# A change to a kernel

A Trainium2 kernel in raw Bass. Each change is traced through the code before it is run; then its result is given, and at the end why.

## The inputs

The reference program's inputs, by name, type and shape:

~~~text
x: float32 [8, 512, 256]
ctx_1024: float32 [8, 512, 256]
mask_1x1xSxS2_bk0: bool [1, 1, 512, 512]
L0_attn_Wq_down: float32 [256, 1024]
L0_attn_Wk_down: float32 [256, 1024]
L0_attn_Wv_down: float32 [256, 1024]
L0_attn_Wq_up_c: float32 [64, 8]
L0_attn_Wq_up_e: float32 [64, 8]
L0_attn_Wk_up_c: float32 [64, 8]
L0_attn_Wk_up_e: float32 [64, 8]
L0_attn_Wv_up: float32 [64, 16]
L0_attn_Wc: float32 [256, 256]
L0_xattn_w_q: float32 [256, 256]
L0_xattn_b_q: float32 [256]
L0_xattn_w_k: float32 [256, 256]
L0_xattn_b_k: float32 [256]
L0_xattn_w_v: float32 [256, 256]
L0_xattn_b_v: float32 [256]
L0_xattn_w_o: float32 [256, 256]
L0_xattn_b_o: float32 [256]
L0_ffn_router_w: float32 [256, 8]
L0_ffn_router_b: float32 [8]
L0_ffn_w1: float32 [8, 256, 1024]
L0_ffn_b1: float32 [8, 1024]
L0_ffn_w2: float32 [8, 1024, 256]
L0_ffn_b2: float32 [8, 256]
~~~

## The kernel

This version passes the check below. Parts that the changes do not touch are left out, as marked.

~~~python
import concourse.bass as bass
from concourse import mybir
from contextlib import ExitStack
F32 = mybir.dt.float32
F32R = mybir.dt.float32r
BF16 = mybir.dt.bfloat16
I32 = mybir.dt.int32
U8 = mybir.dt.uint8
ALU = mybir.AluOpType
ACT = mybir.ActivationFunctionType
AX = mybir.AxisListType
P = 128
B, S, C = 8, 512, 256
H, DH = 16, 16
LAT = 64
TT = S // P
KT = C // P
GROUPS, GH = 4, 4
PAIRS = H // 2
TURNS = 2 * B
NG = TURNS * GROUPS
SPAN = 16 * GROUPS
# ... lines 23 to 28 left out
BIG = float(2 ** 30)
EPS = 1e-5
E_N, DFF, CAP = 8, 1024, 512
NT = B * TT
# ... lines 33 to 36 left out
M_KINDS = ("xt", "qk", "v", "mt", "og", "ot", "y", "xt3", "lg", "bo")
def is_cross(t):
    return t >= B
def turned_by_vector(s):
    return s[0] == "qk" and s[1] == 0 and s[3] == 1
def pooled(s):
    return s[0] == "qk" and (not is_cross(s[1]) or s[2] == 0) and not turned_by_vector(s)
# ... lines 44 to 50 stand in the diff
    at = {}
    def put(u, *step):
        at.setdefault(u, []).append(step)
    for g in range(NG):
        for kt in range(TT):
# ... lines 56 to 60 left out
    for g in range(NG):
# ... lines 62 to 64 left out
        put(16 * g - 7, "shift", g)
        if not is_cross(g // GROUPS):
            for kt in range(TT):
                put(16 * g + 4 * kt + 5, "tri", g, kt)
        put(16 * (g + 1) + 15, "og", g)
# ... lines 70 to 82 stand in the diff
            put(far + (65, 66, 75, 76)[i], "stack", t, i // 2, i % 2)
        put(near + 11, "v", t, 0)
        put(near + 15, "v", t, 1)
        put(own + 50, "resload", t)
        put(after + 3, "ot", t, 0)
# ... lines 88 to 91 left out
        if is_cross(t):
            put(far + (40 if t == B else 20), "split", t)
            put(far - SPAN + 46 if t > B else far + 30, "cload", t)
            put(own + 58, "bias", t)
            put(after + 33, "ln3", t)
            put(after + 45, "table", t)
            put(after + 47, "xt3", t, 0)
            put(after + 51, "xt3", t, 1)
# ... lines 100 to 111 left out
    for u in list(at):
        for s in at[u]:
            if s[0] in M_KINDS and second_reader(s):
                put(u + (0 if s[0] == "xt" and s[1] < 2 else 2), "rest", *s)
    return [s for u in sorted(at) for s in sorted(at[u], key=lambda s: ORDER.get(s[0], len(ORDER)))]
def ordinals(steps, of):
    place = {}
    for s in steps:
        if of(s):
            place[s] = len(place)
    return place
STEPS = program()
M = ordinals(STEPS, lambda s: s[0] in M_KINDS)
BY_M = sorted(M, key=M.get)
HI = ordinals(STEPS, high_first)
FREED = ordinals([s[1:] if s[0] == "rest" else s for s in STEPS if not (s[0] in M_KINDS and second_reader(s))],
                 lambda s: s[0] in M_KINDS and not by_scalar(s))
PO = ordinals(STEPS, pooled)
def attention(nc, x_in, x1, x_out, table, dram, ident, identb, logits):
    ctx = ExitStack()
    with ctx:
        def sb(n, shape, dt):
            return ctx.enter_context(nc.sbuf_tensor(n, shape, dt))
        def sem(n):
            return ctx.enter_context(nc.semaphore(n))
# ... lines 137 to 140 left out
        xin = sb("xin", [P, TT, C], F32)
        xres = sb("xres", [P, TT, C], F32)
        xn = sb("xn", [P, TT, C], F32)
        stats = sb("stats", [P, 2, TT, 6], F32)
        mv = sb("mv", [P, 2, TT, 2], F32)
        lnw = sb("lnw", [P, 2, 4, TT], F32)
# ... lines 147 to 216 left out
        pool_prep = sem("pool_prep")
# ... lines 218 to 227 left out
        pool_chain = sem("pool_chain")
        dve_chain = sem("dve_chain")
        xn_ready = sem("xn_ready")
# ... lines 231 to 234 left out
        m_ready = sem("m_ready")
# ... lines 236 to 246 left out
        pv_done = sem("pv_done")
# ... lines 248 to 277 left out
        def _(sp):
            def xload(t):
                if t > 0:
                    sp.wait_ge(xn_ready, t)
                if is_cross(t):
                    sp.wait_ge(stored, 16 * (t - B + 1))
                sp.dma_start(xin[:, :, :], x_v[t // B][t % B]).then_inc(x_loaded, 16)
# ... lines 285 to 301 left out
            for s in STEPS:
# ... lines 303 to 305 left out
                elif kind == "stack":
                    t, side, r = s[1:]
                    qk = ("qk", t, side, r)
# ... lines 309 to 316 left out
                    elif pooled(qk):
                        sp.wait_ge(q_pool, PO[qk] + 1)
# ... lines 319 to 348 left out
                elif kind == "table":
                    t = s[1]
                    sp.wait_ge(xn3_ready, t - B + 1)
                    sp.dma_start(x_v[3][t - B][:, :, 0:C], xn[:, :, :]).then_inc(rows_stored, 16)
# ... lines 353 to 373 left out
                elif kind == "key":
# ... lines 375 to 377 left out
                    for r in range(2):
                        row = 64 * r + KEY_ROW
                        sp.dma_start(kst[row:row + 1, buf, :, :].bitcast(F32),
                                     key_dram.unsqueeze(1).to_broadcast([1, PAIRS, S])).then_inc(key_row, 16)
# ... lines 382 to 384 left out
        def _(pool):
# ... lines 386 to 389 left out
            nc.gpsimd.memset(tri[:, :], 0.0).then_inc(pool_prep, 1)
            pool.wait_ge(pool_prep, 1)
            nc.gpsimd.affine_select(out=tri[:, S - P:S], in_=tri[:, S - P:S], compare_op=ALU.is_ge, fill=-BIG, base=0,
                                    pattern=[[-1, P]], channel_multiplier=1).then_inc(pool_prep, 1)
            chain = [0]
            def link(ins):
                chain[0] += 1
                ins.then_inc(pool_chain, 1)
                pool.wait_ge(pool_chain, chain[0])
            def deviation(i):
                v, y, a = (lnw[:, i, k, :] for k in range(3))
                link(nc.gpsimd.tensor_scalar(out=v, in0=mv[:, i, :, 1], scalar1=1.0, scalar2=EPS, op0=ALU.mult, op1=ALU.add))
                link(nc.gpsimd.tensor_tensor(out=y, in0=v, in1=half_neg[:, :], op=ALU.pow))
                link(nc.gpsimd.tensor_tensor(out=a, in0=y, in1=y, op=ALU.mult))
                link(nc.gpsimd.tensor_tensor(out=a, in0=a, in1=v, op=ALU.mult))
                link(nc.gpsimd.tensor_scalar(out=a, in0=a, scalar1=-0.5, scalar2=1.5, op0=ALU.mult, op1=ALU.add))
                link(nc.gpsimd.tensor_tensor(out=y, in0=y, in1=a, op=ALU.mult))
            def normalize(x, i, done):
                for t in range(TT):
                    last = nc.gpsimd.tensor_scalar(out=xn[:, t, :], in0=x[:, t, :], scalar1=mv[:, i, t, 0:1],
                                                   scalar2=lnw[:, i, 1, t:t + 1], op0=ALU.subtract, op1=ALU.mult)
                last.then_inc(done, 1)
            def split(hi, lo, src, done):
                link(nc.gpsimd.tensor_scalar(out=hi, in0=src, scalar1=1.0, scalar2=0.0, op0=ALU.mult, op1=ALU.add))
                nc.gpsimd.tensor_tensor(out=lo, in0=src, in1=hi.bitcast(F32), op=ALU.subtract).then_inc(done, 1)
            def run(steps):
                for s in steps:
                    kind = s[0]
# ... lines 418 to 424 stand in the diff
                        if t - 4 >= B:
                            pool.wait_ge(m_ready, M[("xt3", t - 4, 1)] + 1)
                            pool.wait_ge(rows_stored, 16 * (t - 4 - B + 1))
                        normalize(xin, 0, xn_ready)
                    elif kind == "ln3":
# ... lines 430 to 432 left out
                        pool.wait_ge(m_ready, M[("xt", ahead, 1)] + 1)
                        if t > B:
                            pool.wait_ge(m_ready, M[("xt3", t - 1, 1)] + 1)
# ... lines 436 to 441 left out
                    elif kind == "rotate" and pooled(("qk",) + s[1:]):
                        s = ("qk",) + s[1:]
                        t, side, r = s[1:]
                        if is_cross(t):
                            pool.wait_ge(h_done, HI[s] + 1)
                            link(nc.gpsimd.tensor_tensor(out=rope[:, r, :], in0=rope[:, r, :], in1=some_key[:, :], op=ALU.mult))
                        else:
                            evicted(pool, s)
                            src, turn = (rope_of(s)[:, i, :] for i in range(2))
                            link(nc.gpsimd.tensor_tensor(out=turn, in0=turn, in1=sinb, op=ALU.mult))
                            link(nc.gpsimd.tensor_tensor(out=src, in0=src, in1=turn, op=ALU.add))
                    elif kind == "split_qk" and pooled(("qk",) + s[1:]):
# ... lines 454 to 456 left out
                        src = rope[:, r, :] if is_cross(t) else rope_of(("qk",) + s[1:])[:, 0, :]
                        split(qk_h[:, side, r, :], qk_l[:, side, r, :], src, q_pool)
                    elif kind == "tri":
# ... lines 460 to 462 left out
                        nc.gpsimd.affine_select(out=own, in_=own, compare_op=ALU.is_ge, fill=0.0, base=0,
                                                pattern=[[0, GH], [1, P]], channel_multiplier=-1).then_inc(tri_done, 1)
                    elif kind == "split":
                        t = s[1]
                        pool.wait_ge(c_loaded, 16 * (t - B + 1))
                        if t > B:
                            pool.wait_ge(m_ready, M[("v", t - 1, 1)] + 1)
                        split(ct_h[:, :, :], ct_l[:, :, :], craw[:, :, :], ct_split)
                    elif kind == "wsplit":
                        i = s[1]
                        used = (("qk", B - 1, 1, 1), ("v", B - 1, 1), ("y", B - 1, 1))[i]
                        pool.wait_ge(w_raw, (32, 48, 64)[i])
                        pool.wait_ge(m_ready, M[used] + 1)
                        if i == 0:
                            for side in range(2):
                                link(nc.gpsimd.tensor_scalar(out=wqk[:, 0, side, :, :], in0=craw[:, side, :].rearrange("p (a c) -> p a c", a=KT),
                                                             scalar1=1.0, scalar2=0.0, op0=ALU.mult, op1=ALU.add))
                                last = nc.gpsimd.tensor_tensor(out=wqk[:, 1, side, :, :], in0=craw[:, side, :].rearrange("p (a c) -> p a c", a=KT),
                                                               in1=wqk[:, 0, side, :, :].bitcast(F32), op=ALU.subtract)
# ... lines 482 to 495 left out
            nc.gpsimd.memset(vals[:, :, :, :].rearrange("p a b c -> p (a b c)"), 1.0).then_inc(pool_prep, 1)
# ... lines 497 to 500 left out
        def _(pe):
# ... lines 502 to 528 left out
            def run(steps, masked):
                for s in steps:
# ... lines 531 to 535 left out
                    if kind == "pv":
# ... lines 537 to 552 left out
                        if kt == TT - 1 and j == GH - 1:
                            last.then_inc(pv_done, 1)
# ... lines 555 to 595 left out
                    elif kind in ("xt", "xt3"):
                        t, k = s[1:]
                        if kind == "xt":
                            pe.wait_ge(xn_ready, t + 1)
# ... lines 600 to 604 left out
                        for tt in range(TT):
                            if kind == "xt3" and t == TURNS - 1 and k == 0:
                                if tt < TT - 1:
                                    pe.wait_ge(xn3_last, tt + 1)
# ... lines 609 to 631 left out
                    elif kind == "v":
# ... lines 633 to 638 left out
                        for i in range(2):
                            tt = 2 * s[2] + i
# ... lines 641 to 661 left out
                    elif kind == "y":
# ... lines 663 to 668 left out
                        for i in range(2):
                            tt = 2 * s[2] + i
                            last = three(bank[:, i * C:(i + 1) * C], lambda p, k: wo[:, p, k, :], slice(0, C),
                                         ot_h, ot_l, slice(tt * P, (tt + 1) * P), True)
                    if kind in M_KINDS:
                        last.then_inc(m_ready, 1)
# ... lines 675 to 700 left out
            with pe.If(varies == 0):
                run(STEPS[turn:], False)
            with pe.If(varies != 0):
                for s in STEPS[turn:]:
                    run([s], s[0] in ("st", "p1") and is_cross(s[1] // GROUPS))
        @block.scalar
        def _(act):
            def clear(buf):
                for rows, value, done in ((kst, zero, kst_zero), (qst, unit, qst_ones)):
                    for half in range(2):
                        nc.scalar.activation(rows[:, buf, 4 * half:4 * half + 4, :], value[:, :].unsqueeze(2).to_broadcast([P, 4, S]),
# ... lines 712 to 727 left out
            first = STEPS.index(("xt", 0, 1)) + 1
            scores = STEPS.index(("st", 0, 0, 0))
            def step(s):
                kind = s[0]
                if kind == "st":
# ... lines 733 to 735 left out
                    nc.scalar.activation(probs[:, kt, j, 0:n], ps_st[:, i % 2, 0:n], ACT.Exp,
                                         scale=float(DH) ** -0.5).then_inc(exp_done, 1)
                elif kind == "pv" and s[2:] == (TT - 1, GH - 1):
                    g = s[1]
                    act.wait_ge(pv_done, g + 1)
                    if g > 0:
                        act.wait_ge(m_ready, M[("og", g - 1)] + 1)
                    nc.scalar.activation(oraw[:, :], ps_o[:, :], ACT.Copy).then_inc(o_raw, 1)
                elif high_first(s):
                    bank = m_bank(s)
                    act.wait_ge(m_ready, M[s] + 1)
                    if kind == "xt":
# ... lines 748 to 750 left out
                    elif kind == "xt3":
                        t, k = s[1:]
                        if t > B:
                            act.wait_ge(m_ready, M[("lg", t - 1, 1)] + 1)
                        elif k == 0:
                            act.wait_ge(m_ready, M[("bo",)] + 1)
                            act.wait_ge(w_ready, 3)
# ... lines 758 to 764 stand in the diff
                        last.then_inc(h_done, 1)
                    elif kind == "qk" and s[2] == 0:
                        t, side, r = s[1:]
                        act.wait_ge(q_pool, PO[s] - 1)
                        nc.scalar.activation(rope[:, r, :], bank, ACT.Identity, bias=bqk[:, side, r:r + 1]).then_inc(h_done, 1)
                    else:
                        t, side, r = s[1:]
                        act.wait_ge(stacked, 16 * STACK_DMAS * t)
                        nc.scalar.activation(qk_h[:, side, r, :], bank, ACT.Identity, bias=bqk[:, side, r:r + 1]).then_inc(h_done, 1)
            for s in STEPS[:first]:
# ... lines 775 to 780 left out
            for s in STEPS[first:scores]:
# ... lines 782 to 786 left out
            for k in range(KT):
                last = nc.scalar.activation(bv_wide[:, k, :], half_neg[:, 0:1].to_broadcast([P, P]), ACT.Identity, bias=bv[:, k:k + 1], scale=0.0)
            last.then_inc(bv_spread, 1)
            for s in STEPS[scores:]:
                step(s)
        @block.vector
        def _(dve):
            chain = [0]
            def link(ins):
                chain[0] += 1
                ins.then_inc(dve_chain, 1)
                dve.wait_ge(dve_chain, chain[0])
# ... lines 799 to 804 left out
            def run(steps):
                for s in steps:
                    kind = s[0]
                    if kind in ("ln", "ln3"):
                        t = s[1]
                        i = 0 if kind == "ln" else 1
                        src, done = ((xin, stats_ready), (xres, stats3_ready))[i]
                        if kind == "ln":
                            dve.wait_ge(x_loaded, 16 * (t + 1))
                            if t > 0:
                                dve.wait_ge(xn_ready, t)
# ... lines 816 to 819 left out
                        for tt in range(TT):
                            last = nc.vector.bn_stats(stats[:, i, tt, :], src[:, tt, :])
                        link(last)
                        for tt in range(TT):
                            last = nc.vector.bn_aggr(mv[:, i, tt, :], stats[:, i, tt, :])
                        last.then_inc(done, 1)
                        if kind == "ln3" and t == TURNS - 1:
                            dve.wait_ge(last_deviation, 1)
                            for tt in range(TT):
                                nc.vector.tensor_scalar(out=xn[:, tt, :], in0=xres[:, tt, :], scalar1=mv[:, 1, tt, 0:1],
                                                        scalar2=lnw[:, 1, 1, tt:tt + 1], op0=ALU.subtract, op1=ALU.mult
                                                        ).then_inc(xn3_last if tt < TT - 1 else xn3_ready, 1)
                    elif kind == "p1":
# ... lines 833 to 837 left out
                        if i == 0:
                            dve.wait_ge(pool_prep, 3)
                        if n == 0 and g >= 2:
                            dve.wait_ge(m_ready, M[("mt", g - 2)] + 1)
                        bank = ps_p1[:, i % 3, 0:keys]
                        if is_cross(g // GROUPS):
                            nc.vector.tensor_reduce(mx[:, g % 2, at:at + 1], bank, AX.X, ALU.max).then_inc(max_done, 1)
                        else:
# ... lines 846 to 851 stand in the diff
                    elif kind not in M_KINDS or high_first(s):
                        continue
                    bank = m_bank(s)
                    dve.wait_ge(m_ready, M[s] + 1)
                    if high_first(s):
                        dve.wait_ge(h_done, HI[s] + 1)
                    if kind in ("xt", "ot"):
                        hi, lo = (xt_h, xt_l) if kind == "xt" else (ot_h, ot_l)
                        nc.vector.tensor_tensor(out=lo[:, s[2], :], in0=bank, in1=hi[:, s[2], :].bitcast(F32),
                                                op=ALU.subtract).then_inc(m_free, 1)
                    elif kind == "qk":
                        t, side, r = s[1:]
                        if turned_by_vector(s):
# ... lines 865 to 868 left out
                            nc.vector.tensor_tensor(out=a, in0=bank, in1=cosb, op=ALU.mult)
# ... lines 870 to 872 left out
                            link(nc.vector.tensor_tensor(out=b, in0=b, in1=sinb, op=ALU.mult))
                            link(nc.vector.tensor_tensor(out=a, in0=a, in1=b, op=ALU.add))
                            link(nc.vector.tensor_copy(qk_h[:, side, r, :], a))
                            nc.vector.tensor_tensor(out=qk_l[:, side, r, :], in0=a, in1=qk_h[:, side, r, :].bitcast(F32),
                                                    op=ALU.subtract).then_inc(q_vector, 1)
                            dve.wait_ge(q_vector, side + 1)
                        elif not is_cross(t):
# ... lines 880 to 884 left out
                            nc.vector.tensor_tensor(out=a, in0=bank, in1=cosb, op=ALU.mult)
                            nc.vector.stream_shuffle(b, bank, [i ^ 8 for i in range(32)]).then_inc(m_free, 1)
                        else:
                            nc.vector.scalar_tensor_tensor(out=qk_l[:, side, r, :], in0=bank, scalar=bqk[:, side, r:r + 1],
                                                           in1=qk_h[:, side, r, :].bitcast(F32), op0=ALU.add,
# ... lines 890 to 897 stand in the diff
                            out = vals[:, t % 2, 2 * s[2] + i, 0:H * VW].rearrange("p (h e) -> p h e", e=VW)[:, :, 0:DH]
                            src = bank[:, i * C:(i + 1) * C].rearrange("p (h d) -> p h d", h=H)
                            last = nc.vector.tensor_copy(out, src)
                        last.then_inc(m_free, 1)
                    elif kind == "bo":
                        nc.vector.tensor_tensor(out=bo[:, :], in0=bank[:, 0:C], in1=bo[:, :], op=ALU.add).then_inc(m_free, 1)
                    elif kind == "lg":
                        at = (s[1] - B) * TT + 2 * s[2]
                        nc.vector.tensor_tensor(out=logits[:, at:at + 2, :], in0=bank[:, 0:2 * E_N].rearrange("p (t e) -> p t e", e=E_N),
                                                in1=rb[:, :].unsqueeze(1).to_broadcast([P, 2, E_N]), op=ALU.add).then_inc(m_free, 1)
                    elif kind == "mt":
                        if s[1] > 0:
                            dve.wait_ge(shifted, 32 * s[1])
                        nc.vector.tensor_scalar(out=shift[:, :], in0=bank[0:16, 0:P], scalar1=-1.0, scalar2=None,
                                                op0=ALU.mult).then_inc(m_free, 1)
                    elif kind == "og":
# ... lines 914 to 918 left out
                        nc.vector.tensor_tensor(
                            out=ocomp[:, :, (g % GROUPS) * GH * DH:(g % GROUPS + 1) * GH * DH].rearrange("p q (j d) -> p q j d", d=DH),
                            in0=bank.rearrange("p (q j d) -> p q j d", q=TT, d=32)[:, :, :, 0:DH],
                            in1=rec[:, g % 2, :].rearrange("p (q j) -> p q j", q=TT).unsqueeze(3).to_broadcast([P, TT, GH, DH]),
                            op=ALU.mult).then_inc(m_free, 1)
                    elif kind == "y":
                        t = s[1]
                        if is_cross(t):
                            dve.wait_ge(res_bias, t - B + 1)
                        else:
                            dve.wait_ge(xres_loaded, 16 * (t + 1))
# ... lines 930 to 936 stand in the diff
                    last = nc.vector.tensor_tensor(out=head_order(wqk[:, 1, i, ct, :]), in0=head_from(turned[i][:, ct * C:(ct + 1) * C]),
                                                   in1=head_order(wqk[:, 0, i, ct, :]).bitcast(F32), op=ALU.subtract)
                last.then_inc(prep_lo, 1)
            first = STEPS.index(("ln", 0)) + 1
            second = STEPS.index(("rest", "xt", 0, 1)) + 1
            third = STEPS.index(("qk", 0, 1, 1)) + 1
            fourth = STEPS.index(("rest", "xt", 1, 1)) + 1
            nc.vector.memset(ones, 1.0)
            run(STEPS[:first])
            dve.wait_ge(mask_loaded, 16)
            mask_link(nc.vector.tensor_scalar(out=mask_ones, in0=mask_u8, scalar1=1.0, scalar2=None, op0=ALU.mult))
            mask_link(nc.vector.tensor_scalar(out=lower_t[:, :, :], in0=mask_u8, scalar1=BIG, scalar2=-BIG, op0=ALU.mult, op1=ALU.add))
# ... lines 949 to 952 left out
            mask_link(nc.vector.tensor_tensor(out=differs, in0=keepers, in1=keep_all, op=ALU.subtract), False)
            dve.wait_ge(mask_mm, 2)
            mask_link(nc.vector.tensor_reduce(vary_sum, ps_m[:, 1, 0:TT], AX.X, ALU.add))
            nc.vector.tensor_scalar(out=vary[0:1, 0:1], in0=vary_sum[0:1, 0:1], scalar1=0.0, scalar2=None, op0=ALU.is_gt)
            mask_link(nc.vector.tensor_scalar(out=alike, in0=vary_sum, scalar1=0.0, scalar2=None, op0=ALU.is_equal))
            mask_link(nc.vector.tensor_tensor(out=key_cols, in0=keepers.unsqueeze(2).to_broadcast([P, TT, P]),
                                              in1=alike.unsqueeze(2).to_broadcast([P, TT, P]), op=ALU.mult), False)
            low_qk(0)
            low_qk(1)
            run(STEPS[first:second])
# ... lines 963 to 972 stand in the diff
            dve.wait_ge(mask_mm, 3)
            mask_link(nc.vector.tensor_copy(key_mask, ps_o[0:1, :]), False)
            run(STEPS[fourth:])
def mixture(nc, out, table, logits, dram, ident, identb):
    ctx = ExitStack()
    with ctx:
        def sb(n, shape, dt):
            return ctx.enter_context(nc.sbuf_tensor(f"moe_{n}", shape, dt))
        def sem(n):
            return ctx.enter_context(nc.semaphore(f"moe_{n}"))
# ... lines 983 to 997 stand in the diff
        begins = sb("begins", [P, 2, 2], F32)
        need = sb("need", [P, 1], F32)
        up_above = sb("up_above", [P, 2, P], F32)
        up_tied = sb("up_tied", [P, 2, P], F32)
        picked = sb("picked", [P, 2, P], F32)
        rank = sb("rank", [P, 2, P], F32)
        place = sb("place", [P, E_N, NT], I32)
        place_hi = sb("place_hi", [P, E_N, NT], I32)
        place_lo = sb("place_lo", [P, E_N, NT], I32)
        one = sb("one", [P, P], F32)
        before = sb("before", [P, P], BF16)
        own_row = sb("own_row", [P, E_N], BF16)
        same = sb("same", [P, P], BF16)
# ... lines 1011 to 1013 left out
        iota = sb("iota", [P, HI], I32)
        tile_no = sb("tile_no", [P, NT], I32)
        part_no = sb("part_no", [P, 1], F32)
        part_i = sb("part_i", [P, 1], I32)
        hot_hi = sb("hot_hi", [P, 2, NT, HI], BF16)
        hot_lo = sb("hot_lo", [P, 2, NT, LO], BF16)
        hot_id = sb("hot_id", [P, 2, NT, 2, LO], BF16)
# ... lines 1021 to 1023 left out
        ids = sb("ids", [P, E_N, CT], I32)
# ... lines 1025 to 1031 left out
        tok_h = sb("tok_h", [P, 2, KT, CAP], F32R)
        tok_l = sb("tok_l", [P, 2, KT, CAP], F32R)
        relu = sb("relu", [P, 2, CAP], F32)
        hid_h = sb("hid_h", [P, 4, CAP], F32R)
        hid_l = sb("hid_l", [P, 4, CAP], F32R)
# ... lines 1037 to 1039 left out
        ps_h = ctx.enter_context(nc.psum_tensor("moe_ps_h", [P, 2, S], F32))
        ps_y = ctx.enter_context(nc.psum_tensor("moe_ps_y", [P, CT, S], F32))
        in_loaded = sem("in_loaded")
        consts = sem("consts")
        pool_chain = sem("pool_chain")
        dve_chain = sem("dve_chain")
        scores_stored = sem("scores_stored")
        scored = sem("scored")
# ... lines 1048 to 1053 stand in the diff
        begins_ready = sem("begins_ready")
        rank_ready = sem("rank_ready")
        place_turned = sem("place_turned")
        hot_ready = sem("hot_ready")
        id_sum = sem("id_sum")
# ... lines 1059 to 1079 left out
        def hid(buf, e, ft):
            if e == E_N - 1 and ft >= 4:
                term = 0 if buf is hid_h else 1
                return w1[:, (e + 1) % 2, term, (ft - 4) // 2, (ft - 4) % 2 * CAP:((ft - 4) % 2 + 1) * CAP]
# ... lines 1084 to 1086 left out
        def _(sp):
# ... lines 1088 to 1099 left out
            with nc.allow_non_contiguous_dma(reason="8 scores of a row"):
# ... lines 1101 to 1105 left out
        def _(pool):
            n = 0
            for op in (
# ... lines 1109 to 1112 left out
                lambda: nc.gpsimd.iota(iota[:, :], pattern=[[1, HI]], base=0, channel_multiplier=0),
                lambda: nc.gpsimd.iota(tile_no[:, :], pattern=[[1, NT]], base=0, channel_multiplier=0),
                lambda: nc.gpsimd.iota(part_i[:, :], pattern=[[1, 1]], base=0, channel_multiplier=1),
# ... lines 1116 to 1119 left out
            ):
                n += 1
                op().then_inc(pool_chain, 1)
                pool.wait_ge(pool_chain, n)
            pool.sem_inc(consts, 1)
# ... lines 1125 to 1134 left out
            def scatter(e):
                if e > 0:
                    pool.wait_ge(scattered, 16 * CT * e)
                for c in range(CT):
                    pool.wait_ge(weighted, CT * e + (c + 1))
                    nc.gpsimd.indirect_dma_start(out=out[:, :], out_offset=bass.IndirectOffsetOnAxis(ap=ids[:, e, c:c + 1], axis=0),
                                                 in_=part[:, e % 2, c, :], in_offset=None, compute_op=ALU.add).then_inc(scattered, 16)
# ... lines 1142 to 1147 left out
                    gather(e + 2)
                scatter(e)
        @block.tensor
        def _(pe):
            pe.wait_ge(scored, 1)
# ... lines 1153 to 1161 stand in the diff
                nc.tensor.matmul(ps_h[:, 1, 2 * k + 1:2 * k + 2], same[:, :], sums[:, k, 0:1], start=False, stop=(k == 1))
            for h in range(2):
                last = nc.tensor.matmul(ps_h[:, 0, 0:1], same[:, :], sums[:, 0, h:h + 1], start=(h == 0), stop=(h == 1))
            last.then_inc(begins_ready, 1)
            pe.wait_ge(rank_ready, 1)
# ... lines 1167 to 1169 left out
            pe.wait_ge(consts, 1)
            def list_ids(e):
# ... lines 1172 to 1177 left out
                for t in range(NT):
                    last = nc.tensor.matmul(ps_a[0:HI, 0, 0:2 * LO], hot_hi[:, q, t, :], hot_id[:, q, t, :, :].rearrange("p a b -> p (a b)"),
                                            start=(t == 0), stop=(t == NT - 1))
# ... lines 1181 to 1201 left out
            def hidden(e, ft):
# ... lines 1203 to 1207 left out
                for k in range(KT):
                    if ft == 0:
                        pe.wait_ge(t_free, KT * e + k + 1)
                    for wp, xp in ((0, tok_h), (0, tok_l), (1, tok_h)):
                        last = nc.tensor.matmul(ps_h[:, i % 2, :], w1[:, q, wp, k, ft * P:(ft + 1) * P], xp[:, q, k, :],
# ... lines 1213 to 1239 left out
            def keep_busy(n):
                for _ in range(n):
                    nc.tensor.matmul(ps_y[:, CT - 1, :], same[:, :], above[:, :, :].rearrange("p h k -> p (h k)").bitcast(BF16),
# ... lines 1243 to 1266 left out
            pe.wait_ge(w_low, 4 * E_N)
            for ft in range(FT):
                hidden(E_N - 1, ft)
            last_results()
        @block.scalar
# ... lines 1272 to 1277 stand in the diff
                    act.wait_ge(w_loaded[q], 32 * (e // 2 + 1))
                    if e >= 2:
                        act.wait_ge(y_ready, FT * (e - 1))
                if part < 2:
# ... lines 1282 to 1293 left out
            for e in range(E_N):
                for ft in range(FT):
# ... lines 1296 to 1299 left out
                    nc.scalar.activation(relu[:, i % 2, :], ps_h[:, i % 2, :], ACT.Relu, bias=b1[:, e, ft:ft + 1]).then_inc(relu_done, 1)
                    if i >= 4:
                        act.wait_ge(y_ready, min(i - 3, (E_N - 1) * FT))
                    nc.scalar.activation(hid(hid_h, e, ft), ps_h[:, i % 2, :], ACT.Relu, bias=b1[:, e, ft:ft + 1]).then_inc(hid_high, 1)
# ... lines 1304 to 1308 left out
        def _(dve):
            n = [0]
            def link(ins):
                n[0] += 1
                ins.then_inc(dve_chain, 1)
                dve.wait_ge(dve_chain, n[0])
            link(nc.vector.tensor_reduce(top[:, :], logits[:, :, :], AX.X, ALU.max))
            nc.vector.tensor_tensor(out=logits[:, :, :], in0=logits[:, :, :], in1=top[:, :].unsqueeze(2).to_broadcast([P, NT, E_N]),
# ... lines 1317 to 1343 stand in the diff
                        last = nc.vector.tensor_scalar(out=flags[:, h, :], in0=score[:, h, :], scalar1=limit, scalar2=0.0,
                                                       op0=op, op1=ALU.add, accum_out=sums[:, i, h:h + 1])
            dve.wait_ge(consts, 1)
            link(last)
            link(nc.vector.tensor_tensor(out=same_before[:, :], in0=same[:, :], in1=before[:, :], op=ALU.mult))
# ... lines 1349 to 1351 left out
            nc.vector.tensor_scalar(out=need[:, :], in0=ps_h[:, 0, 0:1], scalar1=-1.0, scalar2=float(CAP), op0=ALU.mult, op1=ALU.add)
            link(nc.vector.tensor_copy(begins[:, :, :], ps_h[:, 1, 0:4].rearrange("p (k h) -> p k h", k=2)))
            for i, (up, flags) in enumerate(((up_tied, tied), (up_above, above))):
                for h in range(2):
                    last = nc.vector.tensor_tensor_scan(out=up[:, h, :], data0=one[:, :], data1=flags[:, h, :],
                                                        initial=begins[:, 1 - i, h:h + 1], op0=ALU.mult, op1=ALU.add)
            link(last)
            link(nc.vector.scalar_tensor_tensor(out=picked[:, :, :], in0=up_tied[:, :, :], scalar=need[:, 0:1], in1=tied[:, :, :],
                                                op0=ALU.is_le, op1=ALU.mult))
            nc.vector.scalar_tensor_tensor(out=rank[:, :, :], in0=up_tied[:, :, :], scalar=need[:, 0:1], in1=up_above[:, :, :],
                                           op0=ALU.min, op1=ALU.add)
            link(nc.vector.tensor_tensor(out=picked[:, :, :], in0=picked[:, :, :], in1=above[:, :, :], op=ALU.add))
            nc.vector.tensor_tensor(out=rank[:, :, :], in0=rank[:, :, :], in1=picked[:, :, :], op=ALU.mult).then_inc(rank_ready, 1)
            dve.wait_ge(place_turned, 1)
            def places(some):
                link(nc.vector.tensor_scalar(out=place[:, some, :], in0=ps_a[:, 1, 0:2 * P].rearrange("p (t e) -> p e t", e=E_N)[:, some, :],
                                             scalar1=-1.0, scalar2=None, op0=ALU.add))
                link(nc.vector.tensor_scalar(out=place_hi[:, some, :], in0=place[:, some, :], scalar1=4, scalar2=None, op0=ALU.arith_shift_right))
                link(nc.vector.tensor_scalar(out=place_lo[:, some, :], in0=place[:, some, :], scalar1=LO - 1, scalar2=None, op0=ALU.bitwise_and))
            places(slice(0, 1))
            def one_hots(e):
# ... lines 1373 to 1375 left out
                hi, lo = (v[:, e, :].unsqueeze(2) for v in (place_hi, place_lo))
                nc.vector.tensor_tensor(out=hot_hi[:, q, :, :], in0=hi.to_broadcast([P, NT, HI]),
                                        in1=iota[:, :].unsqueeze(1).to_broadcast([P, NT, HI]), op=ALU.is_equal)
                link(nc.vector.tensor_tensor(out=hot_lo[:, q, :, :], in0=lo.to_broadcast([P, NT, LO]),
                                             in1=iota[:, 0:LO].unsqueeze(1).to_broadcast([P, NT, LO]), op=ALU.is_equal))
                nc.vector.tensor_tensor(out=hot_id[:, q, :, 0, :], in0=hot_lo[:, q, :, :],
                                        in1=tile_no[:, :].unsqueeze(2).to_broadcast([P, NT, LO]), op=ALU.mult)
                nc.vector.tensor_scalar(out=hot_id[:, q, :, 1, :], in0=hot_lo[:, q, :, :], scalar1=part_no[:, 0:1], scalar2=None,
                                        op0=ALU.mult).then_inc(hot_ready, 1)
            def take_ids(e):
# ... lines 1386 to 1388 left out
                nc.vector.scalar_tensor_tensor(out=id_tok[:, q, :], in0=ps_a[0:HI, 0, 0:LO], scalar=float(P), in1=id_part[:, q, :],
                                               op0=ALU.mult, op1=ALU.add).then_inc(id_ready, 1)
            def column_ids(e):
                q = e % 2
                dve.wait_ge(id_spread, e + 1)
                link(nc.vector.tensor_tensor(out=id_wide[:, q, :].rearrange("p (j c) -> p j c", j=4),
                                             in0=ps_a[:, 0, 64:64 + LO].rearrange("p (j c) -> p j c", j=4),
                                             in1=quarter[:, :].unsqueeze(2).to_broadcast([P, 4, 4]), op=ALU.mult))
                with nc.allow_low_precision("one of four is not zero"):
                    nc.vector.tensor_reduce(ids[:, e, :], id_wide[:, q, :].rearrange("p (j c) -> p c j", j=4), AX.X,
                                            ALU.add).then_inc(ids_ready, 1)
            def low_w(e, part):
# ... lines 1401 to 1407 left out
                nc.vector.tensor_tensor(out=out_, in0=raw, in1=hi.bitcast(F32), op=ALU.subtract).then_inc(w_low, 1)
            def low_tokens(e, k):
# ... lines 1410 to 1412 left out
                nc.vector.tensor_tensor(out=tok_l[:, e % 2, k, :], in0=ps_a[:, k, :], in1=tok_h[:, e % 2, k, :].bitcast(F32),
                                        op=ALU.subtract).then_inc(t_free, 1)
# ... lines 1415 to 1438 left out
            for e in range(E_N):
                for ft in range(FT):
# ... lines 1441 to 1443 left out
                    nc.vector.tensor_tensor(out=hid(hid_l, e, ft), in0=relu[:, i % 2, :], in1=hid(hid_h, e, ft).bitcast(F32),
                                            op=ALU.subtract).then_inc(hid_low, 1)
# ... lines 1446 to 1463 left out
                for c in range(CT):
# ... lines 1465 to 1468 left out
                    nc.vector.scalar_tensor_tensor(out=part[:, e % 2, c, :], in0=ps_y[:, c, 0:C], scalar=own[:, e % 2, c:c + 1],
                                                   in1=part[:, e % 2, c, :], op0=ALU.mult, op1=ALU.add).then_inc(weighted, 1)
def layout(inputs):
# ... lines 1472 to 1497 left out
    sign = np.where(np.arange(dim) % 2 == 0, -1.0, 1.0).astype(np.float32)[:, None]
# ... lines 1499 to 1535 left out
~~~

## The check

Each version is built for the chip and then run in the instruction-level simulator with its race detector on. The run must end, and the outputs must be finite and agree with the reference within bounds. A version can fail by a data race, a semaphore race, a deadlock, NaN or inf, wrong values, a read of memory that it has not written, or a refusal by the build. The simulator fills memory that was never written with NaN and refuses most reads of bytes that still belong to an earlier tile.

## Change 1, to the kernel above

~~~diff
--- before.py
+++ after.py
@@ -44,7 +44,7 @@
 def high_first(s):
     return s[0] in ("xt", "ot") or (s[0] == "qk" and is_cross(s[1]) and s[2] == 1) or by_scalar(s)
 def by_scalar(s):
-    return s[0] == "xt3" or (s[0] in ("qk", "v") and is_cross(s[1]) and (s[0] == "v" or s[2] == 0))
+    return s[0] == "xt3" or (s[0] == "v" and (is_cross(s[1]) or s[1] == 0)) or (s[0] == "qk" and is_cross(s[1]) and s[2] == 0)
 def second_reader(s):
     return high_first(s) and not by_scalar(s)
 def program():
@@ -70,13 +70,13 @@
     for t in range(TURNS):
         far, near, own, after = (SPAN * (t + i) for i in (-2, -1, 0, 1))
         put(far - SPAN + 14, "xload", t)
-        put(far - 4 if t == 1 else far + 10, "ln", t)
-        put(far - 4 if t == 1 else far + 13, "norm", t)
-        put(far - 4 if t == 1 else far + 15, "scale", t)
+        put(far - 30 if t == 1 else far + 10, "ln", t)
+        put(far - 28 if t == 1 else far + 13, "norm", t)
+        put(far - 12 if t == 1 else far + 15, "scale", t)
         put(far + (17 if t == 1 else 23), "xt", t, 0)
         put(far + (18 if t == 1 else 27), "xt", t, 1)
         for i in range(4):
-            at_qk = far + ((19, 36, 43, 50) if t == 1 else (35, 43, 51, 59))[i]
+            at_qk = far + ((19, 20, 43, 50) if t == 1 else (35, 43, 51, 59))[i]
             put(at_qk, "qk", t, i // 2, i % 2)
             put(at_qk + 2, "rotate", t, i // 2, i % 2)
             put(at_qk + 4, "split_qk", t, i // 2, i % 2)
@@ -418,7 +418,7 @@
                     if kind == "norm":
                         pool.wait_ge(stats_ready, s[1] + 1)
                         deviation(0)
-                    elif kind == "scale":
+                    elif kind == "scale" and s[1] != 1:
                         t = s[1]
                         if t > 0:
                             pool.wait_ge(m_ready, M[("xt", t - 1, 1)] + 1)
@@ -758,7 +758,10 @@
                         nc.scalar.activation(xnt[:, k, :], bank, ACT.Copy).then_inc(h_done, 1)
                     elif kind == "v":
                         t = s[1]
-                        act.wait_ge(pv_done, GROUPS * (t - 1))
+                        if t == 0:
+                            act.wait_ge(pool_prep, 3)
+                        else:
+                            act.wait_ge(pv_done, GROUPS * (t - 1))
                         for i in range(2):
                             out = vals[:, t % 2, 2 * s[2] + i, 0:H * VW].rearrange("p (h e) -> p h e", e=VW)[:, :, 0:DH]
                             last = nc.scalar.activation(out, bank[:, i * C:(i + 1) * C].rearrange("p (h d) -> p h d", h=H), ACT.Copy)
@@ -846,6 +849,13 @@
                             nc.vector.tensor_tensor_reduce(out=bank, in0=bank, in1=tri[:, S - keys:S], scale=1.0, scalar=-3.0e38,
                                                            op0=ALU.add, op1=ALU.max,
                                                            accum_out=mx[:, g % 2, at:at + 1]).then_inc(max_done, 1)
+                    elif kind == "scale" and s[1] == 1:
+                        dve.wait_ge(pool_chain, 12)
+                        dve.wait_ge(m_ready, M[("xt", 0, 1)] + 1)
+                        for tt in range(TT):
+                            last = nc.vector.tensor_scalar(out=xn[:, tt, :], in0=xin[:, tt, :], scalar1=mv[:, 0, tt, 0:1],
+                                                           scalar2=lnw[:, 0, 1, tt:tt + 1], op0=ALU.subtract, op1=ALU.mult)
+                        last.then_inc(xn_ready, 1)
                     if kind == "rest":
                         s = s[1:]
                         kind = s[0]
@@ -890,8 +900,6 @@
                                                            op1=ALU.subtract).then_inc(m_free, 1)
                     elif kind == "v":
                         t = s[1]
-                        if t == 0:
-                            dve.wait_ge(pool_prep, 3)
                         if t >= 2:
                             dve.wait_ge(pv_done, GROUPS * (t - 1))
                         for i in range(2):
@@ -930,7 +938,6 @@
                         res = xres[:, 2 * s[2]:2 * s[2] + 2, :]
                         nc.vector.tensor_tensor(out=res, in0=bank.rearrange("p (i c) -> p i c", i=2), in1=res,
                                                 op=ALU.add).then_inc(m_free, 1)
-            statistics = [("ln", 1)]
             def low_qk(i):
                 dve.wait_ge(prep_hi, i + 1)
                 for ct in range(KT):
@@ -963,10 +970,9 @@
             dve.wait_ge(prep_hi, 3)
             nc.vector.tensor_tensor(out=wv[:, 1, :, :], in0=turned[2].rearrange("p (a c) -> p a c", a=KT),
                                     in1=wv[:, 0, :, :].bitcast(F32), op=ALU.subtract).then_inc(prep_lo, 1)
-            run(statistics)
             run(STEPS[second:third])
             dve.wait_ge(small_loaded, 80)
-            run([s for s in STEPS[third:fourth] if s not in statistics])
+            run(STEPS[third:fourth])
             dve.wait_ge(prep_hi, 4)
             nc.vector.tensor_tensor(out=wo[:, 1, :, :], in0=wc_raw.rearrange("p (a c) -> p a c", a=KT),
                                     in1=wo[:, 0, :, :].bitcast(F32), op=ALU.subtract).then_inc(prep_lo, 1)
@@ -983,15 +989,24 @@
         FT = DFF // P
         CT = CAP // P
         HI, LO = 32, 16
-        BITS = 30
+        HIGH, LOW, HALF = 8, 7, 0.5
         top = sb("top", [P, NT], F32)
         tot = sb("tot", [P, NT], F32)
         score = sb("score", [P, 2, P], F32)
         ge = sb("ge", [P, 2, P], BF16)
-        thr = sb("thr", [P, 1], I32)
-        cand = sb("cand", [P, 1], I32)
-        won = sb("won", [P, 1], I32)
-        cnt = sb("cnt", [P, 1], BF16)
+        bits = sb("bits", [P, 2, P], I32)
+        high = sb("high", [P, 2, P], F32)
+        low = sb("low", [P, 2, P], F32)
+        steps = sb("steps", [P, 4], F32)
+        cand = sb("cand", [P, 4], F32)
+        follow = sb("follow", [P, 4], F32)
+        met = sb("met", [P, 3], F32)
+        won = sb("won", [P, 1], F32)
+        cnt = sb("cnt", [P, 2], BF16)
+        cnt_sign = sb("cnt_sign", [P, 1], BF16)
+        sign = sb("sign", [P, 2, P], BF16)
+        same_half = sb("same_half", [P, P], BF16)
+        half_all = sb("half_all", [P, 1], BF16)
         above = sb("above", [P, 2, P], F32)
         tied = sb("tied", [P, 2, P], F32)
         sums = sb("sums", [P, 2, 2], BF16)
@@ -1048,6 +1063,9 @@
         exp_in = sem("exp_in")
         exp_out = sem("exp_out")
         cnt_ready = sem("cnt_ready")
+        cnt_signs = sem("cnt_signs")
+        cand_ready = sem("cand_ready")
+        same_ready = sem("same_ready")
         cnt_sum = sem("cnt_sum")
         score_turned = sem("score_turned")
         sums_ready = sem("sums_ready")
@@ -1153,9 +1171,15 @@
             for h in range(2):
                 last = nc.tensor.transpose(ps_a[:, 0, h * P:(h + 1) * P], logits[:, h * NT // 2:(h + 1) * NT // 2, :].rearrange("p t e -> p (t e)"), ident[:, :])
             last.then_inc(score_turned, 1)
-            for k in range(BITS):
+            pe.wait_ge(same_ready, 1)
+            for k in range(HIGH + LOW):
+                if k > 0:
+                    pe.wait_ge(cand_ready, k + 1)
+                nc.tensor.matmul(ps_h[:, 0, 0:1], same[:, :], half_all[:, :], start=True, stop=False)
+                pe.wait_ge(cnt_signs, k + 1)
+                nc.tensor.matmul(ps_h[:, 0, 0:1], same_half[:, :], cnt_sign[:, :], start=False, stop=True)
                 pe.wait_ge(cnt_ready, k + 1)
-                nc.tensor.matmul(ps_h[:, 0, 0:1], same[:, :], cnt[:, :], start=True, stop=True).then_inc(cnt_sum, 1)
+                nc.tensor.matmul(ps_h[:, 0, 1:3], same[:, :], cnt[:, :], start=True, stop=True).then_inc(cnt_sum, 1)
             pe.wait_ge(sums_ready, 1)
             nc.tensor.matmul(ps_h[:, 1, 0:4], same_before[:, :], sums[:, :, :].rearrange("p k h -> p (k h)"), start=True, stop=False)
             for k in range(2):
@@ -1272,6 +1296,10 @@
         def _(act):
             act.wait_ge(exp_in, 1)
             nc.scalar.activation(logits[:, :, :], logits[:, :, :], ACT.Exp).then_inc(exp_out, 1)
+            for k in range(HIGH + LOW):
+                act.wait_ge(cand_ready, k + 1)
+                nc.scalar.activation(sign[:, :, :], high[:, :, :] if k < HIGH else score[:, :, :], ACT.Sign, bias=cand[:, 1:2], scale=-1.0,
+                                     accum_out=cnt_sign[:, :]).then_inc(cnt_signs, 1)
             def high_w(e, part):
                 q = e % 2
                 if part == 0:
@@ -1317,27 +1345,64 @@
                                     op=ALU.subtract).then_inc(exp_in, 1)
             with nc.allow_low_precision("zeros and ones"):
                 link(nc.vector.tensor_reduce(own_row[:, :], identb[:, :].rearrange("p (t e) -> p e t", e=E_N), AX.X, ALU.max))
-            nc.vector.tensor_copy(same[:, :].rearrange("p (t e) -> p t e", e=E_N), own_row[:, :].unsqueeze(1).to_broadcast([P, P // E_N, E_N]))
+            link(nc.vector.tensor_copy(same[:, :].rearrange("p (t e) -> p t e", e=E_N), own_row[:, :].unsqueeze(1).to_broadcast([P, P // E_N, E_N])))
+            nc.vector.memset(half_all[:, :], float(NT * P // 2 // (P // E_N)))
+            nc.vector.tensor_scalar(out=same_half[:, :], in0=same[:, :], scalar1=-HALF, scalar2=None, op0=ALU.mult).then_inc(same_ready, 1)
             dve.wait_ge(exp_out, 1)
             link(nc.vector.tensor_reduce(tot[:, :], logits[:, :, :], AX.X, ALU.add))
             link(nc.vector.reciprocal(tot[:, :], tot[:, :]))
             nc.vector.tensor_tensor(out=logits[:, :, :], in0=logits[:, :, :], in1=tot[:, :].unsqueeze(2).to_broadcast([P, NT, E_N]),
                                     op=ALU.mult).then_inc(scored, 1)
-            nc.vector.memset(cand[:, :], 1 << (BITS - 1))
+            dve.wait_ge(consts, 1)
+            link(nc.vector.tensor_copy(steps[:, :], iota[:, 0:4]))
             dve.wait_ge(score_turned, 1)
             link(nc.vector.tensor_copy(score[:, :, :], ps_a[:, 0, 0:2 * P].rearrange("p (h k) -> p h k", h=2)))
-            for k in range(BITS):
-                bit = 1 << (BITS - 1 - k)
+            link(nc.vector.tensor_scalar(out=bits[:, :, :], in0=score[:, :, :].bitcast(I32), scalar1=2 * LOW, scalar2=None,
+                                         op0=ALU.arith_shift_right))
+            link(nc.vector.tensor_copy(high[:, :, :], bits[:, :, :]))
+            def round_of(k, values, left):
                 with nc.allow_low_precision("counts up to 256 are exact"):
-                    nc.vector.tensor_scalar(out=ge[:, :, :], in0=score[:, :, :], scalar1=cand[:, 0:1].bitcast(F32), scalar2=0.0,
-                                            op0=ALU.is_ge, op1=ALU.add, accum_out=cnt[:, :]).then_inc(cnt_ready, 1)
-                link(nc.vector.tensor_scalar(out=thr[:, :], in0=cand[:, :], scalar1=bit, scalar2=bit >> 1,
-                                             op0=ALU.bitwise_xor, op1=ALU.bitwise_or))
+                    for j in range(2):
+                        last = nc.vector.tensor_scalar(out=ge[:, :, :], in0=values[:, :, :], scalar1=cand[:, j + 2:j + 3], scalar2=0.0,
+                                                       op0=ALU.is_ge, op1=ALU.add, accum_out=cnt[:, j:j + 1])
+                last.then_inc(cnt_ready, 1)
+                if left > 0:
+                    link(nc.vector.scalar_tensor_tensor(out=follow[:, :], in0=steps[:, :], scalar=float(4 ** (left - 1)),
+                                                        in1=cand[:, 0:1].to_broadcast([P, 4]), op0=ALU.mult, op1=ALU.add))
+                else:
+                    link(nc.vector.tensor_scalar(out=follow[:, :], in0=cand[:, 0:1].to_broadcast([P, 4]), scalar1=HALF, scalar2=None, op0=ALU.add))
                 dve.wait_ge(cnt_sum, k + 1)
-                link(nc.vector.tensor_scalar(out=won[:, :], in0=ps_h[:, 0, 0:1], scalar1=float(CAP), scalar2=float(bit),
-                                             op0=ALU.is_ge, op1=ALU.mult))
-                link(nc.vector.tensor_tensor(out=cand[:, :], in0=thr[:, :], in1=won[:, :], op=ALU.bitwise_or))
-            limit = cand[:, 0:1].bitcast(F32)
+                link(nc.vector.tensor_scalar(out=met[:, :], in0=ps_h[:, 0, 0:3], scalar1=float(CAP), scalar2=0.0,
+                                             op0=ALU.is_ge, op1=ALU.add, accum_out=won[:, :]))
+                return nc.vector.scalar_tensor_tensor(out=cand[:, :], in0=won[:, 0:1].to_broadcast([P, 4]), scalar=float(4 ** left),
+                                                      in1=follow[:, :], op0=ALU.mult, op1=ALU.add)
+            nc.vector.tensor_scalar(out=cand[:, :], in0=steps[:, :], scalar1=float(4 ** (HIGH - 1)), scalar2=-HALF,
+                                    op0=ALU.mult, op1=ALU.add).then_inc(cand_ready, 1)
+            dve.wait_ge(cand_ready, 1)
+            for k in range(HIGH):
+                last = round_of(k, high, HIGH - 1 - k)
+                if k < HIGH - 1:
+                    last.then_inc(cand_ready, 1)
+                    dve.wait_ge(cand_ready, k + 2)
+                else:
+                    link(last)
+            link(nc.vector.tensor_scalar(out=bits[:, :, :], in0=score[:, :, :].bitcast(I32), scalar1=4 ** LOW - 1, scalar2=None,
+                                         op0=ALU.bitwise_and))
+            nc.vector.tensor_copy(low[:, :, :], bits[:, :, :])
+            link(nc.vector.tensor_scalar(out=high[:, :, :], in0=high[:, :, :], scalar1=cand[:, 0:1], scalar2=float(4 ** LOW),
+                                         op0=ALU.subtract, op1=ALU.mult))
+            link(nc.vector.tensor_tensor(out=score[:, :, :], in0=high[:, :, :], in1=low[:, :, :], op=ALU.add))
+            nc.vector.tensor_scalar(out=cand[:, :], in0=steps[:, :], scalar1=float(4 ** (LOW - 1)), scalar2=-HALF,
+                                    op0=ALU.mult, op1=ALU.add).then_inc(cand_ready, 1)
+            dve.wait_ge(cand_ready, HIGH + 1)
+            for k in range(LOW):
+                last = round_of(HIGH + k, score, LOW - 1 - k)
+                if k < LOW - 1:
+                    last.then_inc(cand_ready, 1)
+                    dve.wait_ge(cand_ready, HIGH + k + 2)
+                else:
+                    link(last)
+            limit = cand[:, 0:1]
             with nc.allow_low_precision("counts up to 128 are exact"):
                 for i, (flags, op) in enumerate(((above, ALU.is_gt), (tied, ALU.is_equal))):
                     for h in range(2):
~~~

### Trace

1. The hunks in order.
- `by_scalar` gains `("v", 0, *)`, which changes `HI`, `FREED` and who writes `vals[:, 0]`.
- The program moves ln/norm/scale of turn 1 to far-30/-28/-12 and qk(1,0,1) to far+20.
- Pool skips scale 1.
- ACT's `v` branch takes the `pool_prep` wait for t = 0.
- DVE gains scale 1 (`xin`, `mv`, `lnw`, `xn`, `pool_chain`, `xn_ready`) and loses the `pool_prep` wait of `v`.
- The `statistics` list goes.
- In `mixture`, 30 binary rounds become 8+7 radix-4 rounds. New buffers include `bits`, `high`, `low`, `steps`, `follow`, `met`, `cnt_sign`, `sign`, `same_half` and `half_all`. New semaphores are `cnt_signs`, `cand_ready` and `same_ready`. `ps_h[:, 0, 0:3]` is used.

2. Prologue times. For t=0, far=-128: ln -118, norm -115, scale -113, xt -105 and -101, qk -93, -85, -77, -69, v -53 and -49. For t=1, far=-64: ln -94, norm -92, scale -76, xt -47 and -46, qk(1,0,0) -45, qk(1,0,1) -44. `second` follows rest xt(0,1) at -101 and `third` is qk(0,1,1) at -69. So ln 1 and scale 1 both fall in `STEPS[second:third]`. ln 1 opens that slice, just where `run(statistics)` stood, and is executed once.

3. Does `dve.wait_ge(pool_chain, 12)` really cover `lnw[:, 0, 1]` of turn 1? `deviation` links six times. Norm 0 gives 1..6 and norm 1 gives 7..12, and number 12 writes `y`, which is what scale 1 reads. The first pooled rotate, of qk(0,0,0), is at -91, after norm 1 at -92. Its split is at -89. The printed Pool preamble uses `pool_prep`, not `link`. Pool lines 386-389 and 497-500 are left out; no printed line adds a link.

4. Cycle check. DVE's ln 1 waits `x_loaded` 32 and `xn_ready` 1. The latter comes from Pool's scale 0 at -113. Pool's norm 1 waits `stats_ready` 2, raised by ln 1. DVE's scale 1 then waits chain 12 and `m_ready` of xt(0,1), whose PE work is at -101. Nothing in that chain waits for scale 1. DVE's rest xt(0,1) ran before.

5. Can `xn_ready` be met by the wrong engine? Pool increments to 1. PE waits for 1 before xt(0,0), and DVE waits for xt(0,1) before its increment to 2. Pool's scale 2 waits `m_ready` of xt(1,1), which PE reached only after `xn_ready` 2. The increments are totally ordered. The same chain orders `xn` writes.

6. Overwrites around scale 1: ln 2 is later on DVE and `dve.wait_ge(xn_ready, t)` with t=2 comes first. xload(2) waits `xn_ready` 2 before touching `xin`. Norm 2 waits `stats_ready` 3, after scale 1, so `lnw` is safe. Norm 1 overwriting `lnw` follows scale 0 through `xn_ready` 1, ln 1 and `stats_ready` 2.

7. `v` of turn 0. DVE now skips it through `high_first(s): continue`. ACT waits `m_ready`, then `pool_prep` 3, which the `vals` memset raises, then writes `vals[:, 0]` and increments `h_done`. `HI` is built from the same predicate. PE's bank release is in left-out lines; cross-turn `v` was already of this kind.

8. Who now orders DVE's write of `vals[:, 1]` by v(1), at 11, against the memset? In p1 with i == 0 DVE does `dve.wait_ge(pool_prep, 3)`. Shift 0 is at -7 and its p1 maxima precede it, so that wait comes before v(1). v(2) waits `pv_done` 4, after PE consumed ACT's turn-0 values. The removed wait leaves no hole.

9. qk(1,0,1) one unit after qk(1,0,0): Pool rotates at -43 and -42, splits at -41 and -40. Turn-0 stacks are at -63, -62, -53, -52, earlier for SP. The waits on `rope_of` and the split's guard are left out (lines 454-456, 880-884). Pool's rotate needs only its own eviction, so no cycle shows.

10. The integers of the search. Probabilities are at most 1.0, bits 0x3F800000 < 2^30. `bits` = score >> 14 is below 2^16, and the fp32 copy is exact. Round 0 has cand = i·4^7 - 0.5. The three thresholds 1..3 count, `won` is the digit, and cand = won·4^7 + (i·4^6 + cand0). Middle round k=4, left=3: follow has 4^2 steps, digit weight 4^3. At k=7, left=0: follow = cand0 + 0.5, so cand0 ends at the integer prefix.

11. Does the Sign count equal a ge count? ACT computes sign(cand1 - value), never zero because cand is a half integer. Its sum is less-minus-ge, at most 256 in size, exact in bf16. `half_all` = 32·128//2//16 = 128; 16 partitions of an expert give 2048. Adding -0.5·sum gives N/2 - (less-ge)/2 = ge. Correct against CAP=512. The builder's rule on a bf16 `accum_out` of an activation outside `allow_low_precision` is not shown; DVE's is wrapped.

12. The low half: score = (high - prefix)·2^14 + low. With difference 0 this is exact in 0..16383. With difference ≥ 1 it is at least 16384, above every candidate, even rounded. Negative differences give ≤ -1. Seven rounds resolve 14 bits, so `is_gt` and `is_equal` against integer cand0 classify correctly. `low` is copied unlinked, but the linked `high` operation behind it on the FIFO engine completes later.

13. PSUM group: matmul start=True at column 0, accumulation with start=False, then start=True on columns 1:3. The Trainium skill's PSUM page says first_mm clears bits across the bank, not data. Column 0 is finished by then, so its value survives. The next round's start waits `cand_ready` k+1, and that increment follows the linked `met` read. For k=8 it waits 9, raised after the low preparation. No PE/DVE overlap in the bank.

14. Round k=3 by hand: ACT waits `cand_ready` 4, reads cand[1], raises `cnt_signs` 4. DVE raises `cnt_ready` 4. PE uses both, `cnt_sum` 4; DVE writes cand and raises 5. ACT's read of `cand` and `high` precedes DVE's overwrite through `cnt_signs`→PE→`cnt_sum`. PE's read of `cnt_sign` precedes ACT's next write through `cand_ready`. Last, k=14: ACT waits 15; the increments are 1, seven more to 8, then 9 and six more to 15. Matches.

15. The two `ge` writes in a row have no wait between them. Nobody reads `ge`, and the Trainium skill's VectorE page makes the next operation wait for the pipe to empty. `cnt` columns differ; the j=1 completion follows j=0.

16. First writers: `steps` from `iota` after `consts` 1; `same` is linked before `same_half`, and `half_all` precedes the `same_ready` increment. PE waits `same_ready`. `half_neg` is untouched. Growth is about 4.4 KiB per partition; the total cannot be formed. Operands are legal: one PSUM input for `met`, GpSimd has none.

17. Weighing: no printed line gives a race, cycle or wrong count. Riskiest new access is DVE's read of `lnw` in scale 1, closed by `dve.wait_ge(pool_chain, 12)`. Remaining doubt lies in the unwrapped bf16 `accum_out`, left-out rope and bank-release lines, and space. The forecast is a pass.

Verdict before the run: it passes the check (chance of passing: 77 in 100).

### Result

The version was refused by the build.

~~~text
ValueError: Not accumulating in float32! This might be a precision bug. Fix or silence `with nc.allow_low_precision(reason=...):`
  line 1598, in kernel: decoder_layer(nc, dram, out)
  line 1587, in decoder_layer: mixture(nc, out, table, logits, dram, ident, identb)
  line 1295, in mixture: @block.scalar
  line 1301, in _: nc.scalar.activation(sign[:, :, :], high[:, :, :] if k < HIGH else score[:, :, :], ACT.Sign, bias=cand[:, 1:2], scale=-1.0,
~~~

## Trying a fix

Steps 11 and 17 named it: line 1301's Sign activation accumulates into `cnt_sign`, declared BF16, outside any `allow_low_precision`. The refusal needs an F32 sum; its matmul partner `same_half` turns F32 too, keeping operand dtypes equal. The other printed BF16 `accum_out` writes are already wrapped.

~~~diff
--- before.py
+++ after.py
@@ -1004,7 +1004,7 @@
         won = sb("won", [P, 1], F32)
         cnt = sb("cnt", [P, 2], BF16)
-        cnt_sign = sb("cnt_sign", [P, 1], BF16)
+        cnt_sign = sb("cnt_sign", [P, 1], F32)
         sign = sb("sign", [P, 2, P], BF16)
-        same_half = sb("same_half", [P, P], BF16)
+        same_half = sb("same_half", [P, P], F32)
         half_all = sb("half_all", [P, 1], BF16)
         above = sb("above", [P, 2, P], F32)
~~~

The sign sum becomes F32, so the refused condition is gone, and the matmul of `same_half` by `cnt_sign` has two F32 operands. Multiples of 0.5 stay exact, and every semaphore stays as it was. The widening costs 258 data bytes per partition against an unknown total. That space and the race and value checks, which the refusal kept from running, are the remaining risks; a pass is likelier than not. Chance of passing: 77 in 100.

The patched version failed with a data race.

~~~text
RaceCondition: Single-core race (core 0)
WRITE(moe_ge) without proper synchronization with prior op WRITE(moe_ge) which is DVE instruction #2190, but this WRITE is only synchronized with DVE instructions through #2189.
Prior Instruction I-25833 : DVE TensorScalarPtr wait:S[moe_cand_ready]>=1 out=[dt.bfloat16@moe_ge_set:[[256, 128], [1, 256]], dt.bfloat16@moe_cnt_set:[[2, 128], [1, 1]]] in=[dt.float32@moe_high_set:[[256, 128], [1, 256]], dt.float32@moe_cand_set+2:[[4, 128], [1, 1]], 0] op0=AluOpType.is_ge reverse0=False op1=AluOpType.add reverse1=False apply_transpose=False is_tensor_scalar_addr=False is_scalar_tensor_tensor=False is_tensor_tensor_scan=False negate_second_output=False 
[cut]
~~~

### A second try, on top of the first

The F32 patch worked: the build now accepts the version, and a second fault that the refusal hid shows. The prior write of `moe_ge` is DVE instruction 2190, the round-0 comparison with `cand` column 2 and `cnt` column 0; the later write is known complete only through 2189. The message is cut before naming it, but `round_of` issues the j=1 comparison next, into the same `ge`, with no wait between. Step 15 excused this by absent readers and the draining pipe; two writes still need order. Change 1 set it off by doubling the comparison. A repair must wait after j=0; `link` supplies that without another buffer. Across rounds, the linked `follow` already orders `ge`. Other printed rewrites in the new search, such as those of `bits`, `high`, `score` and `cand`, follow links or semaphore waits.

~~~diff
--- before.py
+++ after.py
@@ -1366,4 +1366,6 @@
                         last = nc.vector.tensor_scalar(out=ge[:, :, :], in0=values[:, :, :], scalar1=cand[:, j + 2:j + 3], scalar2=0.0,
                                                        op0=ALU.is_ge, op1=ALU.add, accum_out=cnt[:, j:j + 1])
+                        if j == 0:
+                            link(last)
                 last.then_inc(cnt_ready, 1)
                 if left > 0:
~~~

The first comparison now raises `dve_chain`, and the Vector engine waits for that count before the second writes `ge`. The second still raises `cnt_ready`, so each instruction keeps one increment and the cross-engine counts stay unchanged. The wait depends only on its own engine, so no cycle arises, and no space is added. Later search instructions and the values remain untested, but their printed waits close, so a pass is likely. Chance of passing: 85 in 100.

The patched version passed the check.

The pass confirms that the two patches together clear the check; the patched version was not run on a chip. They cure both faults and keep the change. They give up 258 bytes per partition. No printed line reads `ge`, so the added wait orders two writes whose bytes reach no output. The second forecast's "each instruction keeps one increment" is false for j=0, which had none before the patch. The first try's "The refusal needs an F32 sum" is too strong, since the message also offers the context. The second try's "known complete only through 2189" misreads the report: the later write is ordered after Vector engine instructions only through 2189. Its "must wait" is too strong as well, since a separate buffer for each comparison would leave no shared bytes.

## Why change 1 failed

The builder demands a float32 accumulator for an activation's `accum_out` unless the call itself stands inside `nc.allow_low_precision`. The rule comes from the message. Before the change, the printed bf16 accumulators, `cnt` and `sums`, were written only inside that context.

The second rule concerns writes. Two writes of the same SBUF bytes need a wait that covers the first one's completion or, on one engine, an explicit drain, even with no reader; the race report bears this out for the Vector engine. The Trainium skill's VectorE page makes the gap between two operations a start-to-start one and not a visibility fence, so the pipe drain is no substitute. Before the change, a round wrote `ge` once, and the linked `thr` operation behind it had completed before the next round wrote `ge` again.

On a chip. The build refuses this version, so no program exists and nothing reaches a chip.

The trace in hindsight. Step 11 reached the deciding line and left it open: "The builder's rule on a bf16 `accum_out` of an activation outside `allow_low_precision` is not shown; DVE's is wrapped." Step 17 counted it as leftover doubt and forecast a pass. The printed code gave more warning than that: the bf16 `own_row` and the integer `ids` reductions also stand inside the context, while the new `cnt_sign` has none. Step 11's proof that the sum is exact was sound, but it does not answer a rule about the declared dtype.

Step 15 closed the two writes of `ge` on the pipe drain and on the absence of a reader. The run of the first patch showed that this was too weak: the detector asks for order between the writes. Step 17's "no printed line gives a race, cycle or wrong count" was therefore false as to the race, since both comparisons of `round_of` are printed.

Step 16 put the growth at "about 4.4 KiB per partition". The printed buffers of the change give less: `bits`, `high` and `low` take 1024 bytes each, `sign` 512 and `same_half` 256, and the small ones come to less than 100 bytes, so the growth is about 3.8 KiB. The figure played no part in either failure.

To carry over. When a change adds an activation's `accum_out` into a non-float32 operand, check that the call itself stands inside `nc.allow_low_precision`; exact sums do not excuse it from the builder's check. When it doubles a write to a scratch buffer in SBUF, look for a wait between the two writes even if nobody reads the buffer.
